# A change to a kernel

A Trainium2 kernel in raw Bass. Each change is traced through the code before it is run; then its result is given, and at the end why.

## The inputs

From the reference program:

~~~python
kernel_name = 'mk_flamingo_gated_d1_seqx_r4_9b02d5'
~~~

The reference program's inputs, by name, type and shape:

~~~text
x: float32 [1, 2048, 256]
ctx_1024: float32 [1, 1601, 256]
g_xattn: float32 [1]
g_ffn: float32 [1]
L0_xattn_ln_l_w: float32 [256]
L0_xattn_ln_l_b: float32 [256]
L0_xattn_ln_c_w: float32 [256]
L0_xattn_ln_c_b: float32 [256]
L0_xattn_Wq: float32 [256, 1024]
L0_xattn_Wkv: float32 [256, 2048]
L0_xattn_Wo: float32 [1024, 256]
L0_xattn_bo: float32 [256]
L0_ffn_w_gate: float32 [768, 256]
L0_ffn_w_up: float32 [768, 256]
L0_ffn_w_down: float32 [256, 768]
~~~

## The kernel

This version passes the check below. Parts that the changes do not touch are left out, as marked.

~~~python
from contextlib import ExitStack
import concourse.bass as bass
from concourse import mybir
ALU = mybir.AluOpType
ACT = mybir.ActivationFunctionType
AX_X = mybir.AxisListType.X
F32 = mybir.dt.float32
F32R = mybir.dt.float32r
I16 = mybir.dt.int16
I32 = mybir.dt.int32
U16T = mybir.dt.uint16
P = 128
N, S, DM = 2048, 1601, 256
H, DH = 16, 64
FF = 768
QB = 32
KT = DM // P
PAIRS = H // 2
NB = 512
NBS = N // NB
# ... lines 21 to 24 left out
HALF = P // 2
KEYS = FULL * P + HALF
CTXW = KEYS + HALF + 1
SB = -(-S // NB)
LN3 = ST + NT
SEGS = PAIRS * NBS
PREP0 = 7
PREP = (4, 5, 0, 1, 2, 3)
ORDER = [(t // NBS, t % NBS) for t in range(SEGS - 2 * NBS)]
ORDER += [(PAIRS - 2, b) for b in range(NBS - 1)] + [(PAIRS - 1, b) for b in range(NBS - 1)]
ORDER += [(PAIRS - 2, NBS - 1), (PAIRS - 1, NBS - 1)]
WT0 = ORDER.index((PAIRS - 1, 0))
TURNED = (2, 0, 1)
WT_AT = {14: [(2, 0)], 15: [(2, 1)], 16: [(2, 2)],
         WT0: [(0, 0), (0, 1)], WT0 + 1: [(0, 2), (1, 0)], WT0 + 2: [(1, 1), (1, 2)]}
WT_ORDER = [key for t in sorted(WT_AT) for key in WT_AT[t]]
ROWS_AT = FULL - 5
ROWS = ((SEGS - 3, FULL - 1), (SEGS - 2, FULL), (SEGS - 1, FULL)) + tuple((SEGS - 1, st) for st in range(ROWS_AT, FULL))
H_NORM_AT = {4: (0,), 5: (1, 2), 6: (3,), 7: (4, 5), 8: (6,), 9: (7,)}
O_BUFS = 6
DENS = [(t, t + 1) for t in range(0, WT0 - 1, 2)] + [(t,) for t in range(WT0 - 1, SEGS - 1)]
E_BUFS = 6
EPS = 1e-5
CLIP = 11.0
EXP_LO, EXP_HI = 1.6701700790245659e-05, 59874.14171519782
MAGIC = 12582912.0
QMAX = 32767.0
ROOT_MAGIC = 1597463007.0
NEWTON = 3
WMAX = 7.0
U16 = 65536.0
FT = FF // P
WBLK = FF // QB
FC = 2 * NB
FCH = FT * N // FC
GROUPS = NT // 2
GI_BUFS = 4
# ... lines 62 to 69 stand in the diff
def cols_of(b):
    return min(NB, KEYS - b * NB)
def steps_of(t):
    return FULL + (t + 1) % 2
def tiles_to(t, st=0):
    return (2 * FULL + 1) * (t // 2) + (FULL + 1) * (t % 2) + st
def by_rows(t, st):
    return (t, st) in ROWS
def sum_order(t):
    tiles = [1] + ([FULL] if t % 2 else []) + list(range(2, FULL)) + ([] if t % 2 else [FULL])
    return [st for st in tiles if not by_rows(t, st)]
def sum_place(t, st):
    return sum_order(t).index(max(st, 1)) + 1
def sums_to(t, n=0):
    return sum(len(sum_order(s)) for s in range(t)) + n
def sums_after(t, st):
    t = t + 1 if st == FULL else t
    return sums_to(t, sum_place(t, st))
def tile_at(g):
    pair, st = divmod(g, 2 * FULL + 1)
    return (2 * pair, st) if st <= FULL else (2 * pair + 1, st - FULL - 1)
class Seg:
    def __init__(self, t0):
        self.t0 = t0
    def count(self, per_segment, c):
        return per_segment * self.t0 + c
    def next(self):
        return Seg(self.t0 + 1)
def ctx_at(t):
    return t if t < 4 else t + 4
def lat_at(t):
    return t + 4 if t < 4 else t + ST
def first_of(p):
    return ORDER.index((p, 0))
def last_of(p):
    return ORDER.index((p, NBS - 1))
def kv_blocks(t):
# ... lines 107 to 113 left out
def rows_turned(i):
    return sum(2 * len(segs) for segs in DENS[:i])
def tile_by_rows(segs):
    return next((st for t, st in ROWS if t == segs[0] and t < SEGS - 1), None)
def rows_landed(i):
    return rows_turned(i) + sum(2 for segs in DENS[:i] if tile_by_rows(segs) is not None)
def dens_whole(i):
    return i + sum(1 for segs in DENS[:i] if tile_by_rows(segs) is not None)
# ... lines 122 to 165 left out
def attention_ffn(nc, x, ctx_rows, g_xattn, g_ffn, ln_l_w, ln_l_b, ln_c_w, ln_c_b,
# ... lines 167 to 170 left out
    with ExitStack() as ctx:
        def sb(name, shape, dt=F32, stack=ctx):
            return stack.enter_context(nc.sbuf_tensor(name, shape, dt))
        def sem(name):
            return ctx.enter_context(nc.semaphore(name))
        xacc = sb("xacc", [P, NT, DM])
        z = sb("z", [P, NT, DM])
# ... lines 178 to 182 left out
        bo_t = sb("bo_t", [P, DM])
# ... lines 184 to 187 left out
        fst = sb("fst", [P, 6, 32])
# ... lines 189 to 193 left out
        wdT = sb("wdT", [P, 2, FT, DM], F32R)
# ... lines 195 to 198 left out
        with ExitStack() as att:
# ... lines 200 to 222 left out
            wo_raw = sb("wo_raw", [P, 2, DM], stack=att)
            wo_g = sb("wo_g", [P, 2, DM], stack=att)
# ... lines 225 to 228 left out
            cblocks = [e_flat[:, 4 * 2 * NB:5 * 2 * NB], acc[:, 1, :, :].rearrange("p h n -> p (h n)"),
                       acc[:, 2, :, :].rearrange("p h n -> p (h n)"), e_flat[:, 5 * 2 * NB:5 * 2 * NB + DM]]
            cblocks = [a.rearrange("p (t d) -> p t d", d=DM) for a in cblocks]
        with ExitStack() as ffn:
            fsc = sb("fsc", [P, 5, 4], stack=ffn)
# ... lines 234 to 236 left out
            gt = sb("gt", [P, FT, N], stack=ffn)
            gi_more = sb("gi_more", [P, 2, 2, NB], I16, stack=ffn)
            with ExitStack() as first:
                hT = sb("hT", [P, 2, KT, N], F32R, stack=first)
                up = sb("up", [P, FT, N], stack=first)
            ui = sb("ui", [P, FT, N], I16, stack=ffn)
            sb("pad2", [P, (2 * KT * N - FT * N // 2)], stack=ffn)
            ohl_rows = sb("ohl_rows", [P, 4, N], F32R, stack=ffn)
            ohl = ohl_rows[:, :, 0:FT * DM].rearrange("p (g i) (f d) -> p g i f d", g=2, f=FT)
            oi = sb("oi", [P, 2, FT, DM], I16, stack=ffn)
        zf = z[:, :, :].rearrange("p t d -> p (t d)")
        hi16 = zf[:, 0:N].bitcast(I16)
        sg = zf[:, 0:2 * FC].rearrange("p (a f n) -> p a f n", a=2, f=2)
        gi = zf[:, 2 * FC:3 * FC].bitcast(I16).rearrange("p (a f n) -> p a f n", a=2, f=2)
        g_signed = zf[:, 2 * FC:2 * FC + FT * NB // 2].bitcast(I16).rearrange("p (f n) -> p f n", f=FT)
        su = zf[:, 3 * FC:4 * FC].bitcast(U16T).rearrange("p (a f n) -> p a f n", a=2, f=2)
        wpiece = [zf[:, FF * n:FF * n + FF] for n in range(5)] + [wdown1[:, :]]
        psum = nc.psum_tensor("ps", [P, 8, NB], F32)
        ps = ctx.enter_context(psum)
        ps_s, ps_o, ps_m = ps[:, 0:4, :], ps[:, 4:6, :], ps[:, 6:8, :]
        sc = ps_s.rearrange("p (a h) n -> p a h n", h=2)
        in_ctx, in_x = [sem(f"in_ctx{b}") for b in range(SB)], [sem(f"in_x{b}") for b in range(NBS)]
        in_ctx_late = sem("in_ctx_late")
        in_cols, in_gates, in_bias, in_w = sem("in_cols"), sem("in_gates"), sem("in_bias"), sem("in_w")
        w_loaded = [sem("w_loaded0"), sem("w_loaded1")]
        ident_zero, ident_done = sem("ident_zero"), sem("ident_done")
        dve_chain = sem("dve_chain")
        ctx_norm, lat_norm, lat_root, lat_pool = sem("ctx_norm"), sem("lat_norm"), sem("lat_root"), sem("lat_pool")
        w_inverse, w_scaled, w_round, w_quant = sem("w_inverse"), sem("w_scaled"), sem("w_round"), sem("w_quant")
        tanh_done, wo_scaled, bias_added, bias_scaled = sem("tanh_done"), sem("wo_scaled"), sem("bias_added"), sem("bias_scaled")
        in_wq, in_wkv = sem("in_wq"), sem("in_wkv")
        kvl_stored, klb_landed, vl_landed, wl_mult, wl_done = sem("kvl_stored"), sem("klb_landed"), sem("vl_landed"), sem("wl_mult"), sem("wl_done")
        el_exp, el_clip, el_stored, el_cols_landed = sem("el_exp"), sem("el_clip"), sem("el_stored"), sem("el_cols_landed")
        ebc_landed, el_spread_landed, den_whole, o_fixed, o_part = sem("ebc_landed"), sem("el_spread_landed"), sem("den_whole"), sem("o_fixed"), sem("o_part")
        job_ready = [sem("job_ready0"), sem("job_ready1")]
        job_taken = [sem("job_taken0"), sem("job_taken1")]
        w_high = sem("w_high")
        halves_done, rows_begun = sem("halves_done"), sem("rows_begun")
        h_stats, h_pow, h_root_pool, half_neg_done = sem("h_stats"), sem("h_pow"), sem("h_root_pool"), sem("half_neg_done")
        last_spread, o_scaled, gi_first = sem("last_spread"), sem("o_scaled"), sem("gi_first")
        scores_ready, exp_done, clip_done, pv_done = sem("scores_ready"), sem("exp_done"), sem("clip_done"), sem("pv_done")
        summed = sem("summed")
        o_half, o_out = sem("o_half"), sem("o_out")
        den_landed, inv_done, inv_stored, inv_landed = sem("den_landed"), sem("inv_done"), sem("inv_stored"), sem("inv_landed")
# ... lines 281 to 286 stand in the diff
        f1_ready, f1_out = sem("f1_ready"), sem("f1_out")
        gi_scalar, peak_gi, peak_sig, peak_su = sem("gi_scalar"), sem("peak_gi"), sem("peak_sig"), sem("peak_su")
        gi_done, sig_done, su_done = sem("gi_done"), sem("sig_done"), sem("su_done")
        gs_done, gq_done, ui_done, o_done = sem("gs_done"), sem("gq_done"), sem("ui_done"), sem("o_done")
        oi_done, o_high, o_low = sem("oi_done"), sem("o_high"), sem("o_low")
        f2_ready, f2_out, stored = sem("f2_ready"), sem("f2_out"), sem("stored")
        block = ctx.enter_context(nc.Block())
        def await_job(eng, key, seg=None):
            eng.wait_ge(job_ready[bank_of(key)], place_of(key, seg) + 1)
        def await_taken(eng, key, seg=None):
            eng.wait_ge(job_taken[bank_of(key)], place_of(key, seg) + 1)
        def await_all_taken(eng, keys, seg=None):
            for bank in range(2):
                mine = [key for key in keys if bank_of(key) == bank]
                if mine:
                    await_taken(eng, max(mine, key=JOBS.get), seg)
        def segments(eng, run):
            for t in range(SEGS):
                run(Seg(t))
        def chunk(a, e):
            f, b = 2 * (e // NBS), e % NBS
            return a[:, f:f + 2, b * NB:(b + 1) * NB]
        def h_piece(j):
            return hi16[:, j * NB:(j + 1) * NB]
        def f1_place(c):
            m, c = divmod(c, FT * NBS)
            return m, c // (2 * NBS) * 2 + c % 2, c // 2 % NBS
        def w_at(m, part, j):
# ... lines 315 to 320 stand in the diff
            return sum(1 for n in range(e + 1) if gi_by_scalar(n) == by_scalar)
        def up_src(e):
            if e < FCH - UP_HELD:
                return chunk(up, e)
            first = (FT * NBS + 2 * e) % 7
            return ps[:, first:first + 2, :]
        def gi_by_scalar(e):
            return e in GI_SCALAR
        @block.sync
        def _(sp):
            def load_ctx(b):
                sp.dma_start(cblocks[b],
                             ctx_rows[0, b * NB:(b + 1) * NB, :].rearrange("(t p) d -> p t d", p=P)).then_inc(in_ctx[b], 16)
            def load_x(b):
                sp.dma_start(xacc[:, 4 * b:4 * b + 4, :],
                             x[0, b * NB:(b + 1) * NB, :].rearrange("(t p) d -> p t d", p=P)).then_inc(in_x[b], 16)
            for half in range(2):
                sp.dma_start(cblocks[0][:, 2 * half:2 * half + 2, :],
                             ctx_rows[0, DM * half:DM * half + DM, :].rearrange("(t p) d -> p t d", p=P)).then_inc((in_ctx[0], in_ctx_late)[half], 16)
            load_x(0)
            for n, a in enumerate((ln_l_w, ln_l_b, ln_c_w, ln_c_b)):
                sp.dma_start(cols[:, n, :], a.rearrange("(k p) -> p k", k=KT), allow_slow_non_contiguous=True).then_inc(in_cols, 16)
            for n, a in enumerate((g_xattn, g_ffn)):
                sp.dma_start(gates[:, n:n + 1], a.rearrange("(a n) -> a n", a=1).to_broadcast([P, 1])).then_inc(in_gates, 16)
            def load_pair(p, parity):
                for n, (w, at) in enumerate(((Wq, 0), (Wkv, 0), (Wkv, H * DH))):
                    sp.dma_start(wst[:, parity, n, :, :],
                                 w[:, bass.ds(P * p + at, P)].rearrange("(k q) n -> q k n", q=P)).then_inc(w_loaded[parity], 16)
                sp.dma_start(wo_raw[:, parity, :], Wo[bass.ds(P * p, P), :]).then_inc(w_loaded[parity], 16)
            load_pair(0, 0)
            load_ctx(1)
            sp.dma_start(bo_t[:, :], bo.rearrange("(a n) -> a n", a=1).to_broadcast([P, DM])).then_inc(in_bias, 16)
            load_ctx(2)
            sp.dma_start(cblocks[SB - 1][0:SLAST, 0, :], ctx_rows[0, (ST - 1) * P:S, :]).then_inc(in_ctx[SB - 1], 16)
            for b in range(1, NBS):
                load_x(b)
            load_pair(1, 1)
# ... lines 358 to 385 left out
            def load_ffn_weights():
                await_taken(sp, ("lT", NBS - 1, 1))
                for n, w in enumerate((w_gate, w_up)):
                    sp.dma_start(zf[:, n * FT * DM:(n + 1) * FT * DM].rearrange("p (t d) -> p t d", d=DM),
# ... lines 390 to 443 left out
        def _(pool):
# ... lines 445 to 461 left out
            def run(seg):
                t0 = seg.t0
                p, b = ORDER[t0]
                if b == 0:
                    pool.wait_ge(w_loaded[p % 2], (p // 2 + 1) * 64)
                    if p >= 2:
                        await_job(pool, ("y", last_of(p - 2), 1), seg)
                    pool.tensor_tensor(wo_g[:, p % 2, :], wo_raw[:, p % 2, :], tg[:, 0:1].to_broadcast([P, DM]),
                                       ALU.mult).then_inc(wo_scaled, 1)
            segments(pool, run)
            def h_roots(turn, first, end):
                a, y, u, m = (lnt[:, j, first:end] for j in range(4))
                n = 6 * turn
                pool.wait_ge(half_neg_done, 1)
                pool.wait_ge(h_stats, turn + 2)
                pool.tensor_scalar(a, mv[:, first:end, 1], 1.0, EPS, ALU.mult, ALU.add).then_inc(h_pow, 1)
                pool.wait_ge(h_pow, n + 1)
                pool.tensor_tensor(y, a, half_neg[:, 0:1].to_broadcast([P, end - first]), ALU.pow).then_inc(h_pow, 1)
                pool.wait_ge(h_pow, n + 2)
                pool.tensor_tensor(u, y, y, ALU.mult).then_inc(h_pow, 1)
                pool.wait_ge(h_pow, n + 3)
                pool.tensor_tensor(u, u, a, ALU.mult).then_inc(h_pow, 1)
                pool.wait_ge(h_pow, n + 4)
                pool.tensor_scalar(u, u, -0.5, 1.5, ALU.mult, ALU.add).then_inc(h_pow, 1)
                pool.wait_ge(h_pow, n + 5)
                pool.tensor_tensor(y, y, u, ALU.mult).then_inc(h_pow, 1)
                pool.wait_ge(h_pow, n + 6)
                pool.tensor_tensor(m, mv[:, first:end, 0], y, ALU.mult).then_inc(h_root_pool, 1)
                pool.wait_ge(h_root_pool, 2 * turn + 1)
                pool.tensor_scalar(m, m, -1.0, 1.0, ALU.mult, ALU.mult).then_inc(h_root_pool, 1)
            h_roots(0, LN3, LN3 + 2 * NBS)
            h_roots(1, LN3 + 2 * NBS, LN3 + 3 * NBS)
            for e in range(FCH):
                pool.wait_ge(sig_done, e + 1)
                if e >= 2:
                    pool.wait_ge(gs_done, e - 1)
                pool.tensor_scalar(su[:, e % 2, :, :], sg[:, e % 2, :, :], U16, 1.0, ALU.mult, ALU.mult).then_inc(su_done, 1)
# ... lines 499 to 504 stand in the diff
            nc.scalar.activation(tg[:, :], gates[:, :], ACT.Tanh).then_inc(tanh_done, 1)
            def take_T(key, dst, n, w):
                k = key[2]
                await_job(act, key)
                nc.scalar.activation(dst[:, k, key[1] * NB:key[1] * NB + w], ps_m[:, bank_of(key), 0:w], ACT.Identity,
                                     bias=cols[:, n + 1, k:k + 1], scale=cols[:, n, k:k + 1]).then_inc(job_taken[bank_of(key)], 1)
            def q_take(seg, t):
                key = ("q", t)
                await_job(act, key, seg)
                nc.scalar.copy(qb[:, t % 2, :], ps_m[:, bank_of(key), :]).then_inc(job_taken[bank_of(key)], 1)
            def k_take(seg, p, b):
                key, w = ("k", p, b), cols_of(b)
                await_job(act, key, seg)
                nc.scalar.copy(kb[p % 2][:, b * NB:b * NB + w], ps_m[:, bank_of(key), 0:w]).then_inc(job_taken[bank_of(key)], 1)
            def v_take(seg, p, b):
                key = ("v", p, b)
                await_job(act, key, seg)
                if b < SB - 1:
                    nc.scalar.copy(vb[:, p % 2, 4 * b:4 * b + 4, :],
                                   ps_m[:, bank_of(key), :].rearrange("p (t n) -> p t n", n=P)).then_inc(job_taken[bank_of(key)], 1)
                else:
                    nc.scalar.copy(vb[:, p % 2, FULL, :], ps_m[:, bank_of(key), 0:P]).then_inc(job_taken[bank_of(key)], 1)
            def ctx_take(b):
                for k in range(KT):
                    take_T(("cT", b, k), ctxT, 2, min(NB, CTXW - b * NB))
            def lat_take(b):
                for k in range(KT):
                    take_T(("lT", b, k), latT, 0, NB)
            act.wait_ge(in_cols, 64)
            ctx_take(0)
            k_take(None, 0, 0)
            lat_take(0)
            v_take(None, 0, 0)
            q_take(None, 0)
            def w_take(m, j):
                key = ("wT", m, j)
# ... lines 541 to 552 left out
            def h_normalise(t):
                n = LN3 + t
                nc.scalar.activation(z[:, t, :], xacc[:, t, :], ACT.Identity,
                                     bias=lnt[:, 3, n:n + 1], scale=lnt[:, 1, n:n + 1]).then_inc(h_norm, 1)
# ... lines 557 to 571 left out
            def el_take():
# ... lines 573 to 575 left out
                nc.scalar.activation(el_one[:, :], ps_m[:, bank_of(key), :], ACT.Exp,
                                     scale=float(DH) ** -0.5).then_inc(job_taken[bank_of(key)], 1)
            def run(seg):
                t0 = seg.t0
                for st in range(steps_of(t0)):
# ... lines 581 to 591 left out
                    nc.scalar.activation(e_buf[:, g % E_BUFS, :, :], sc[:, g % 2, :, :], ACT.Exp,
                                         scale=float(DH) ** -0.5).then_inc(exp_done, 1)
# ... lines 594 to 643 left out
            for j in range(KT * NBS):
                k, b = j % KT, j // KT
                if k == 0:
                    act.wait_ge(hT_ready, max(j, 6) + 1)
                    nc.scalar.activation(h_piece(j), ps[:, j, :], ACT.Copy, scale=fsc[:, 0, 2:3]).then_inc(h_int_a, 1)
                act.wait_ge((h_int_a, h_int_v)[k], b + 1)
                nc.scalar.copy(hT[:, 0, k, b * NB:(b + 1) * NB], h_piece(j)).then_inc(h_high, 1)
            half = FT * NBS
            def f1_take(c):
                m, f, b = f1_place(c)
                act.wait_ge(f1_ready, c + 1)
                if c == FT * NBS - 1:
                    act.wait_ge(last_top, 1)
                nc.scalar.copy((gt, up)[m][:, f, b * NB:(b + 1) * NB], ps[:, c % 7, :]).then_inc(f1_out, 1)
            for c in range(half):
                f1_take(c)
            for e in range(FCH):
                if e == 0:
                    act.wait_ge(scale_done, 2)
                    act.wait_ge(h_low, KT * NBS)
                    nc.scalar.activation(gi_at(1), chunk(gt, 1), ACT.Copy, scale=fsc[:, 1, 2:3]).then_inc(gi_scalar, 1)
                if e >= 2:
                    act.wait_ge(su_done, e - 1)
                if gi_by_scalar(e):
                    act.wait_ge(gi_scalar, gi_count(e, True))
                else:
                    act.wait_ge(gi_done, gi_count(e, False))
                nc.scalar.activation(sg[:, e % 2, :, :], gi_at(e), ACT.Sigmoid, scale=fsc[:, 1, 1:2]).then_inc(sig_done, 1)
                if e == 1:
                    act.wait_ge(peak_gi, 1)
                    nc.scalar.activation(peak[:, 1:2], peak_i[:, :], ACT.Sigmoid, scale=fsc[:, 1, 1:2]).then_inc(peak_sig, 1)
                if e < FCH - UP_HELD:
                    f1_take(half + 2 * e)
                    f1_take(half + 2 * e + 1)
                if e and gi_by_scalar(e + 1):
                    if e + 1 >= GI_BUFS:
                        act.wait_ge(gs_done, e + 2 - GI_BUFS)
                    nc.scalar.activation(gi_at(e + 1), chunk(gt, e + 1), ACT.Copy,
                                         scale=fsc[:, 1, 2:3]).then_inc(gi_scalar, 1)
# ... lines 683 to 697 stand in the diff
                    e = BY_BLOCK[SIGNED + n // 2]
                    ins = nc.scalar.activation(chunk(ui, e), up_src(e), ACT.Copy, scale=fsc[:, 2, 2:3])
                ins.then_inc(signed_done, 1)
            for m in range(2):
                act.wait_ge(oi_done, m + 1)
                nc.scalar.copy(ohl[:, 0, 0, :, P * m:P * m + P], oi[:, 0, :, P * m:P * m + P]).then_inc(o_high, 1)
            for g in range(1, GROUPS):
                act.wait_ge(oi_done, g + 2)
                if g >= 2:
                    act.wait_ge(f2_ready, g - 1)
                nc.scalar.copy(ohl[:, g % 2, 0, :, :], oi[:, g % 2, :, :]).then_inc(o_high, 1)
                for n in SIGNED_AT.get(g, ()):
                    signed_integers(n)
        @block.vector
        def _(dve):
            chain = [0]
            def link(ins):
                chain[0] += 1
                ins.then_inc(dve_chain, 1)
                dve.wait_ge(dve_chain, chain[0])
            def moments(at, src, ready=None, done=None):
                for n, a in enumerate(src):
                    if ready and n in ready:
                        dve.wait_ge(*ready[n])
                    ins = dve.bn_stats(stats[0:a.shape[0], at + n, :], a)
                link(ins)
                for n, a in enumerate(src):
                    ins = dve.bn_aggr(mv[0:a.shape[0], at + n, :], stats[0:a.shape[0], at + n, :])
                if done is not None:
                    ins.then_inc(done, 1)
                else:
                    link(ins)
            def inverse_root(*spans):
                for first, end, c1, c0 in spans:
                    ins = dve.tensor_scalar(lnt[:, 0, first:end], mv[:, first:end, 1], c1, c0, ALU.mult, ALU.add)
                link(ins)
                a, y, u = (lnt[:, j, spans[0][0]:spans[-1][1]] for j in range(3))
                link(dve.tensor_scalar(y.bitcast(I32), a.bitcast(I32), -0.5, ROOT_MAGIC, ALU.mult, ALU.add))
# ... lines 736 to 744 left out
            def top(dst, src):
                return dve.tensor_reduce(dst, src, AX_X, ALU.max, apply_absolute_value=True)
            def root_step(first, end, k, c1=1.0, c0=EPS):
# ... lines 748 to 751 left out
                elif k == 1:
                    ins = dve.tensor_scalar(y.bitcast(I32), a.bitcast(I32), -0.5, ROOT_MAGIC, ALU.mult, ALU.add)
                elif k == 2 + 3 * NEWTON:
# ... lines 755 to 757 left out
                elif k % 3 == 2:
                    ins = dve.tensor_tensor(u, y, y, ALU.mult)
                elif k % 3 == 0:
# ... lines 761 to 767 left out
            def h_tops(b):
                dve.wait_ge(h_norm, 4 * b + 4)
                top(fst[:, 0, 2 * b:2 * b + 2],
# ... lines 771 to 821 left out
            def w_scales(n):
# ... lines 823 to 825 left out
                link(top(wsc[:, w, 0, :], blocks))
# ... lines 827 to 832 left out
            def w_low(m, j):
                key = ("wT", m, j)
                dve.wait_ge(w_high, WT_ORDER.index((m, j)) + 1)
# ... lines 836 to 870 left out
            def add_bias(b):
# ... lines 872 to 874 left out
                dve.tensor_tensor(rows, rows, bo_t[:, :].unsqueeze(1).to_broadcast([P, 4, DM]), ALU.add).then_inc(bias_added, 1)
# ... lines 876 to 892 left out
            def scale_out(seg, t):
# ... lines 894 to 896 left out
                dve.tensor_tensor(oT[:, t % O_BUFS, :], oT[:, t % O_BUFS, :], rden[:, DENS[i].index(t), :], ALU.mult).then_inc(norm_done, 1)
# ... lines 898 to 910 left out
            def add_y(seg, t, half):
# ... lines 912 to 917 left out
                dve.tensor_tensor(dst, ps_m[:, bank_of(key), :].rearrange("p (t d) -> p t d", d=DM), dst,
                                  ALU.add).then_inc(job_taken[bank_of(key)], 1)
            def run(seg):
                t0 = seg.t0
                for st in range(steps_of(t0)):
# ... lines 923 to 930 left out
                    elif st == 0 and t0 % 2 and not by_rows(t0 - 1, FULL):
                        add_shared(t0 - 1)
                    elif st == 0 and t0 and t0 % 2 == 0 and not by_rows(t0 - 1, FULL - 1):
                        add_e(Seg(t0 - 1), FULL - 1)
                    elif st == 1 and t0:
# ... lines 936 to 942 left out
                    if st == (2 if kv_blocks(t0) else 1):
                        for t in scaled_in(t0):
                            add_last_key(t, DENS[turn_of(t)].index(t))
# ... lines 946 to 962 left out
                    if st == 2 and PREP0 <= t0 < PREP0 + 3 * len(PREP):
# ... lines 964 to 966 left out
                        elif third == 1:
# ... lines 968 to 997 left out
            for half in range(2):
                dst = xacc[:, n + 2 * half:n + 2 * half + 2, :]
                dve.wait_ge(y_last_ready, half + 1)
                dve.tensor_tensor(dst, ps[:, 2 * half:2 * half + 2, 0:DM], dst, ALU.add).then_inc(y_last_taken, 1)
# ... lines 1002 to 1006 left out
            top(fst[:, 0, 2 * NBS - 1:2 * NBS], z[:, n + 2:n + 4, :].rearrange("p t d -> p (t d)"))
            dve.wait_ge(h_norm, NT - 2)
            top(fst[:, 0, 2 * NBS - 2:2 * NBS - 1], z[:, n:n + 2, :].rearrange("p t d -> p (t d)")).then_inc(h_top, 1)
            def scale_of(n, w, pieces, turn, between=None):
                top(fsc[:, n:n + w, 0], fst[:, n:n + w, 0:pieces]).then_inc(col_ready, 1)
# ... lines 1012 to 1015 left out
                scale, inverse = fsc[:, n:n + w, 1], fsc[:, n:n + w, 2]
                link(top(most, ps[:, 7, 0:P * w].rearrange("p (w q) -> p w q", q=P)))
                link(dve.scalar_tensor_tensor(out=raw, in0=most, scalar=1.0 / QMAX, in1=real, op0=ALU.mult, op1=ALU.mult))
                link(dve.tensor_scalar(scale, raw, 1e-12, None, ALU.max))
                link(dve.reciprocal(inverse, scale))
# ... lines 1021 to 1024 left out
            def h_integers(j):
                dve.wait_ge(hT_ready, max(j, 6) + 1)
                dve.tensor_scalar(h_piece(j), ps[:, j, :], fsc[:, 0, 2:3], None, ALU.mult).then_inc(h_int_v, 1)
            h_integers(1)
            link(dve.tensor_scalar(pre[:, 1:3], pre[:, 1:3], fsc[:, 0, 1:2], None, ALU.mult))
# ... lines 1030 to 1037 left out
            def up_top(e):
                if e < FCH - UP_HELD:
                    return f1_top(1, e)
                dve.wait_ge(f1_ready, pieces + 2 * e + 2)
                return top(fst[:, 2, 2 * e:2 * e + 2], up_src(e))
            def f1_top(m, e):
                dve.wait_ge(f1_out, pieces * m + 2 * e + 2)
                return top(fst[:, 1 + m, 2 * e:2 * e + 2], chunk((gt, up)[m], e))
            def gate_peak(e):
                return dve.tensor_reduce(fst[:, 5, 2 * e:2 * e + 2], chunk(gt, e), AX_X, ALU.max)
            def gate_integers(e):
                if e >= GI_BUFS:
                    dve.wait_ge(gs_done, e + 1 - GI_BUFS)
                dve.tensor_scalar(gi_at(e), chunk(gt, e), fsc[:, 1, 2:3], None, ALU.mult).then_inc(gi_done, 1)
            dve.memset(fst[:, 3, :], 0.0)
            dve.memset(fst[:, 4, :], 0.0)
            for e in range(FCH - 1):
                f1_top(0, e)
                if 0 < e < FCH - 2:
                    gate_peak(e - 1)
            _, f, b = f1_place(pieces - 2)
            dve.wait_ge(f1_out, pieces - 1)
            top(fst[:, 1, pieces - 2:pieces - 1], gt[:, f, b * NB:b * NB + NB])
            dve.wait_ge(f1_ready, pieces)
            top(fst[:, 1, pieces - 1:pieces], ps[:, (pieces - 1) % 7, :]).then_inc(last_top, 1)
            dve.wait_ge(last_top, 1)
            scale_of(1, 1, pieces, 1, lambda: gate_peak(FCH - 3))
            link(dve.tensor_scalar(pre[:, 3:4], fsc[:, 1, 1:2], 1.0 / U16, None, ALU.mult))
            gate_integers(0)
            gate_peak(FCH - 2)
            dve.wait_ge(f1_out, pieces)
            link(gate_peak(FCH - 1))
            link(dve.tensor_reduce(peak[:, 0:1], fst[:, 5, 0:pieces], AX_X, ALU.max))
            dve.tensor_scalar(peak_i[:, :], peak[:, 0:1], fsc[:, 1, 2:3], None, ALU.mult).then_inc(peak_gi, 1)
            for e in range(FCH):
                dve.wait_ge(su_done, e + 1)
                dve.tensor_tensor_reduce(chunk(gt, e), gi_at(e), su[:, e % 2, :, :], -1.0, 0.0, ALU.mult, ALU.max,
                                         fst[:, 3, e:e + 1]).then_inc(gs_done, 1)
                if 2 <= e < FCH - 3 and not gi_by_scalar(e + 3):
                    gate_integers(e + 3)
                if e == 2:
                    dve.wait_ge(peak_gi, 1)
                    dve.wait_ge(peak_su, 1)
                    dve.tensor_tensor(fst[:, 3, FCH:FCH + 1], peak_i[:, :], peak_u[:, :], ALU.mult)
                ins = up_top(e)
                if e < 2 and not gi_by_scalar(e + 3):
                    gate_integers(e + 3)
            dve.wait_ge(gs_done, FCH)
# ... lines 1086 to 1109 stand in the diff
                                          op0=ALU.mult, op1=ALU.mult))
            def out_integers(g, r0=0, r1=DM):
                if g >= 2:
                    dve.wait_ge(o_high, g)
                    dve.wait_ge(o_low, g - 1)
                if DM * g >= NB * LATE:
                    dve.wait_ge(signed_done, FT)
                    n0 = DM * g - NB * LATE
# ... lines 1118 to 1124 stand in the diff
                dve.wait_ge(oi_done, g + 2)
                dve.tensor_tensor(ohl[:, g % 2, 1, :, :], oi[:, g % 2, :, :], ohl[:, g % 2, 0, :, :].bitcast(F32),
                                  ALU.subtract).then_inc(o_low, 1)
            def result(g):
                dve.wait_ge(f2_ready, g + 1)
                if g >= GROUPS // 2:
                    dve.wait_ge(oi_done, GROUPS + 1)
                dve.scalar_tensor_tensor(out=z[:, 2 * g:2 * g + 2, :], in0=ps[:, g % 4, :].rearrange("p (t d) -> p t d", d=DM),
                                         scalar=fsc[:, 4, 3:4], in1=xacc[:, 2 * g:2 * g + 2, :],
                                         op0=ALU.mult, op1=ALU.add).then_inc(f2_out, 1)
            def last_result(m):
                g = GROUPS - 1
                dve.wait_ge(f2_ready, g + 1 + m)
                dve.scalar_tensor_tensor(out=z[:, 2 * g + m, :], in0=ps[:, (g + m) % 4, 0:DM], scalar=fsc[:, 4, 3:4],
                                         in1=xacc[:, 2 * g + m, :], op0=ALU.mult, op1=ALU.add).then_inc(f2_out, 1)
            for m in range(2):
                out_integers(0, P * m, P * m + P)
            for g in range(GROUPS):
                if g + 1 < GROUPS:
                    out_integers(g + 1)
                out_low(g)
                if g >= 2:
                    result(g - 2)
            result(GROUPS - 2)
            last_result(0)
            last_result(1)
        @block.tensor
        def _(pe):
            def bank_free(key, seg=None):
                n = place_of(key, seg)
                if JOBS[key] >= 2:
                    pe.wait_ge(job_taken[bank_of(key)], n)
                return ps_m[:, bank_of(key), :]
            def transposes(key, tiles, apart=P):
                bank = bank_free(key)
                for i, (r, src) in enumerate(tiles):
                    ins = pe.transpose(bank[:, apart * i:apart * i + r], src, ident[0:r, 0:r])
# ... lines 1162 to 1235 left out
            def y_job(seg, t, half):
# ... lines 1237 to 1241 left out
                for m in range(2):
                    n0 = P * (2 * half + m)
                    for part in y_parts(t):
                        ins = pe.matmul(bank[:, DM * m:DM * m + DM], oT[:, part % O_BUFS, n0:n0 + P], wo_g[:, ORDER[part][0] % 2, :],
                                        start=(part == y_parts(t)[0]), stop=(part == t))
                ins.then_inc(job_ready[bank_of(key)], 1)
            def y_last(t, q, last):
                ins = pe.matmul(ps[:, q, 0:DM], oT[:, t % O_BUFS, P * q:P * q + P], wo_g[:, ORDER[t][0] % 2, :], start=not last, stop=last)
                if last and q % 2:
# ... lines 1251 to 1362 left out
            def w_transposes(key):
                _, m, j = key
                pe.wait_ge(w_quant, 2 * TURNED.index(m) + 2)
                tiles = []
                for n in range(4 * j, 4 * j + 4):
                    if m < 2:
                        k, f = n // FT, n % FT
                        at = DM * (FT * m + f) + P * k
# ... lines 1371 to 1375 left out
            def run(seg):
                t0 = seg.t0
                steps = steps_of(t0)
                for st in range(steps):
                    if st + 2 < steps:
                        scores(seg, st + 2)
                    elif t0 + 1 < SEGS:
# ... lines 1383 to 1386 left out
                    for key in [k for at, k in segment_jobs(t0) if at == st]:
# ... lines 1388 to 1390 left out
                        elif kind == "q":
                            q_job(seg, t0 + 1, loaded(ORDER[t0 + 1][0], seg))
                        elif kind == "k":
                            k_job(seg, key[1], key[2], loaded(key[1], seg))
                        elif kind == "v":
                            v_job(seg, key[1], key[2], loaded(key[1], seg))
                        elif kind == "y":
                            y_job(seg, key[1], key[2])
                        elif kind == "cT":
                            ctx_transpose(key[1], key[2])
                        elif kind == "lT":
                            lat_transpose(key[1], key[2])
                        elif kind == "kvl":
                            kvl_job()
                        elif kind == "el":
# ... lines 1406 to 1439 left out
            def spread_max(n, w, turn):
# ... lines 1441 to 1443 left out
                for j in range(w):
                    ins = pe.matmul(ps[:, 7, P * j:P * j + P], fsc[:, n + j, 0:1].to_broadcast([P, P]), ident[:, :],
                                    start=True, stop=True)
                ins.then_inc(spread_ready, 1)
            def split(out_ap, lhs, rhs, first, last):
                for n, (i, j) in enumerate(((0, 0), (0, 1), (1, 0))):
                    ins = pe.matmul(out_ap, lhs(i), rhs(j), start=(first and n == 0), stop=(last and n == 2))
# ... lines 1451 to 1461 left out
                if b == NBS - 1:
                    pe.wait_ge(h_tail, 2)
                for i in range(4):
                    ins = pe.transpose(ps[:, j, P * i:P * i + P], z[:, 4 * b + i, P * k:P * k + P], ident[:, :])
                ins.then_inc(hT_ready, 1)
            pe.wait_ge(h_int_a, 1)
            keep_clock(0, 5)
            half = FT * NBS
            def first_gates():
                for c in range(2):
                    pe.wait_ge((h_int_a, h_int_v)[c], 1)
                for k in range(KT):
                    pe.wait_ge(h_high, k + 1)
                    for c in range(2):
                        for i in range(2):
                            pe.matmul(ps[:, c, :], wgu[:, 0, i, k, P * c:P * c + P], hT[:, 0, k, 0:NB], start=(k == 0 and i == 0), stop=False)
                pe.wait_ge(h_low, KT)
                for c in range(2):
                    for k in range(KT):
                        ins = pe.matmul(ps[:, c, :], wgu[:, 0, 0, k, P * c:P * c + P], hT[:, 1, k, 0:NB], start=False, stop=(k == KT - 1))
                    ins.then_inc(f1_ready, 1)
            first_gates()
            for c in range(2, 2 * half):
                m, f, b = f1_place(c)
                if c < 2 * NBS and c % 2 == 0:
                    pe.wait_ge(h_low, KT * b + KT)
                if c < 7:
                    pe.wait_ge((h_int_a, h_int_v)[c % 2], c // 2 + 1)
                else:
                    pe.wait_ge(f1_out, c - 6)
                for k in range(KT):
                    ins = split(ps[:, c % 7, :], lambda i: wgu[:, m, i, k, P * f:P * f + P],
                                lambda j: hT[:, j, k, b * NB:(b + 1) * NB], k == 0, k == KT - 1)
                ins.then_inc(f1_ready, 1)
                if c == half:
                    spread_max(1, 1, 1)
# ... lines 1498 to 1504 stand in the diff
            def down(out_ap, g, m, i, weights, first, last):
                for f in range(FT):
                    for n, j in enumerate(weights):
                        ins = pe.matmul(out_ap, ohl[:, g % 2, i, f, P * m:P * m + P], wdT[:, j, f, :],
                                        start=(first and f == 0 and n == 0), stop=(last and f == FT - 1 and n == len(weights) - 1))
                return ins
            for g in range(GROUPS):
                bank = [ps[:, g % 4, DM * m:DM * m + DM] for m in range(2)]
                if g >= 4:
                    pe.wait_ge(f2_out, g - 3)
                if g == 0:
                    for m in range(2):
                        pe.wait_ge(o_high, m + 1)
                        down(bank[m], g, m, 0, (0, 1), m == 0, False)
                    pe.wait_ge(o_low, 1)
                    for m in range(2):
                        ins = down(bank[m], g, m, 1, (0,), False, m == 1)
                    ins.then_inc(f2_ready, 1)
                    continue
                pe.wait_ge(o_low, g + 1)
                if g == GROUPS - 1:
                    bank[1] = ps[:, (g + 1) % 4, 0:DM]
                for m in range(2):
                    if g == GROUPS - 1 and m == 1:
                        pe.wait_ge(f2_out, g - 2)
                    down(bank[m], g, m, 0, (0, 1), True, False)
                    ins = down(bank[m], g, m, 1, (0,), False, True)
                    if g == GROUPS - 1 and m == 0:
                        ins.then_inc(f2_ready, 1)
                ins.then_inc(f2_ready, 1)
_INS = ['x', 'ctx_1024', 'g_xattn', 'g_ffn', 'L0_xattn_ln_l_w', 'L0_xattn_ln_l_b', 'L0_xattn_ln_c_w', 'L0_xattn_ln_c_b',
        'L0_xattn_Wq', 'L0_xattn_Wkv', 'L0_xattn_Wo', 'L0_xattn_bo', 'L0_ffn_w_gate', 'L0_ffn_w_up', 'L0_ffn_w_down']
def kernel(**inputs):
    import numpy as _np
    import concourse.bacc as _bacc
    from concourse import mybir as _mybir
# ... lines 1541 to 1547 left out
    args.append(nc.dram_tensor("out_0_dram", (1, N, DM), F32, kind="ExternalOutput").ap())
# ... lines 1549 to 1551 left out
~~~

## The check

Each version is built for the chip and then run in the instruction-level simulator with its race detector on. The run must end, and the outputs must be finite and agree with the reference within bounds. A version can fail by a data race, a semaphore race, a deadlock, NaN or inf, wrong values, a read of memory that it has not written, or a refusal by the build. The simulator fills memory that was never written with NaN and refuses most reads of bytes that still belong to an earlier tile.

## Change 1, to the kernel above

~~~diff
--- before.py
+++ after.py
@@ -62,8 +62,12 @@
 GI_SCALAR = (1, 2, 5, 7, 9, 10, 11)
 UP_HELD = 3
 LATE = NBS - 1
-BY_BLOCK = [e for e in range(FCH) if e % NBS != LATE] + [e for e in range(FCH) if e % NBS == LATE]
+BY_BLOCK = [1, 0, 2, 5, 4, 6, 8, 9, 10] + [e for e in range(FCH) if e % NBS == LATE]
 SIGNED = FCH - FCH // NBS
+GI_VECTOR = (0, 2, 3)
+POOL_BLOCK = 0
+BY_POOL = (1, 4, 6)
+POOL_TOP_AT = {3: 1, 7: 4, 9: 6}
 SIGNED_AT = {2: (0, 1, 2), 3: (3, 4), 4: (5,)}
 def rows_of(st):
     return P if st < ST - 1 else SLAST
@@ -281,6 +285,7 @@
         norm_done = sem("norm_done")
         y_last_ready, y_last_taken = sem("y_last_ready"), sem("y_last_taken")
         h_tail, signed_done, last_top = sem("h_tail"), sem("signed_done"), sem("last_top")
+        p_done = sem("p_done")
         h_norm, h_root, h_top, hT_ready, h_int_a, h_int_v, h_high, h_low = sem("h_norm"), sem("h_root"), sem("h_top"), sem("hT_ready"), sem("h_int_a"), sem("h_int_v"), sem("h_high"), sem("h_low")
         col_ready, spread_ready = sem("col_ready"), sem("spread_ready")
         scale_done = sem("scale_done")
@@ -315,6 +320,13 @@
             if m == 2:
                 return wdT[:, part, :, :].rearrange("p f d -> p (f d)")[:, j * NB:(j + 1) * NB]
             return wgu[:, m, part, :, :].rearrange("p k f -> p (k f)")[:, j * NB:(j + 1) * NB]
+        def gq_count(n):
+            return n + 1 - sum(1 for v in GI_VECTOR if v <= n)
+        def product_taken(eng, n):
+            if n in BY_POOL:
+                eng.wait_ge(p_done, BY_POOL.index(n) + 1)
+            elif n >= 0:
+                eng.wait_ge(o_done, n + 1 - sum(1 for v in BY_POOL if v < n))
         def gi_at(e):
             return (gi, gi_more)[e % GI_BUFS // 2][:, e % 2, :, :]
         def gi_count(e, by_scalar):
@@ -499,6 +511,11 @@
                 if e == 1:
                     pool.wait_ge(peak_sig, 1)
                     pool.tensor_scalar(peak_u[:, :], peak[:, 1:2], U16, 1.0, ALU.mult, ALU.mult).then_inc(peak_su, 1)
+            for n in BY_POOL:
+                e = BY_BLOCK[n]
+                pool.wait_ge(gq_done, gq_count(n))
+                pool.wait_ge(ui_done, n + 1)
+                pool.tensor_tensor(chunk(gt, e).bitcast(I32), chunk(gt, e).bitcast(I32), chunk(up, e).bitcast(I32), ALU.mult).then_inc(p_done, 1)
         @block.scalar
         def _(act):
             act.wait_ge(in_gates, 32)
@@ -683,15 +700,16 @@
             act.wait_ge(scale_done, 3)
             for n, e in enumerate(BY_BLOCK):
                 form = ACT.Copy if n < SIGNED else ACT.Abs
-                nc.scalar.activation(chunk(ui, e), up_src(e), form, scale=fsc[:, 2, 2:3]).then_inc(ui_done, 1)
-                if n == 0:
+                u_int = chunk(up, e).bitcast(I32) if n in BY_POOL else chunk(ui, e)
+                nc.scalar.activation(u_int, up_src(e), form, scale=fsc[:, 2, 2:3]).then_inc(ui_done, 1)
+                if n in GI_VECTOR:
                     continue
-                if n >= GI_BUFS:
-                    act.wait_ge(o_done, n + 1 - GI_BUFS)
-                nc.scalar.activation(gi_at(n), chunk(gt, e), form, scale=fsc[:, 3, 2:3]).then_inc(gq_done, 1)
+                product_taken(act, n - GI_BUFS)
+                g_int = chunk(gt, e).bitcast(I32) if n in BY_POOL else gi_at(n)
+                nc.scalar.activation(g_int, chunk(gt, e), form, scale=fsc[:, 3, 2:3]).then_inc(gq_done, 1)
             def signed_integers(n):
                 f = n // 2 * 2
-                act.wait_ge(o_done, FCH)
+                act.wait_ge(o_done, FCH - len(BY_POOL))
                 if n % 2 == 0:
                     ins = nc.scalar.activation(g_signed[:, f:f + 2, :], chunk(gt, BY_BLOCK[SIGNED + n // 2]), ACT.Copy, scale=fsc[:, 3, 2:3])
                 else:
@@ -1086,24 +1104,37 @@
             link(ins)
             scale_of(2, 2, pieces, 2)
             link(dve.tensor_tensor(pre[:, 4:5], fsc[:, 3, 1:2], fsc[:, 2, 1:2], ALU.mult))
-            dve.tensor_scalar(gi_at(0), chunk(gt, 0), fsc[:, 3, 2:3], None, ALU.mult).then_inc(gi_first, 1)
+            def product_gates(n):
+                product_taken(dve, n - GI_BUFS)
+                dve.tensor_scalar(gi_at(n), chunk(gt, BY_BLOCK[n]), fsc[:, 3, 2:3], None, ALU.mult).then_inc(gi_first, 1)
+            product_gates(0)
             for n, e in enumerate(BY_BLOCK):
-                if n == 0:
-                    dve.wait_ge(gi_first, 1)
-                else:
-                    dve.wait_ge(gq_done, n)
-                dve.wait_ge(ui_done, n + 1)
-                if n < SIGNED:
+                if n not in BY_POOL:
+                    if n in GI_VECTOR:
+                        dve.wait_ge(gi_first, GI_VECTOR.index(n) + 1)
+                    else:
+                        dve.wait_ge(gq_done, gq_count(n))
+                    dve.wait_ge(ui_done, n + 1)
+                if n in BY_POOL:
+                    pass
+                elif n < SIGNED:
                     dve.tensor_tensor(chunk(gt, e), gi_at(n), chunk(ui, e), ALU.mult).then_inc(o_done, 1)
                 else:
-                    dve.wait_ge(o_done, n - 1)
+                    product_taken(dve, n - 2)
                     dve.tensor_tensor_reduce(sg[:, n % 2, :, :], gi_at(n), chunk(ui, e), 1.0, 0.0, ALU.mult, ALU.max,
                                              fst[:, 4, 2 * e:2 * e + 1]).then_inc(o_done, 1)
-                if 1 <= n <= SIGNED:
+                if n + 1 in GI_VECTOR:
+                    product_gates(n + 1)
+                if 1 <= n <= SIGNED and n - 1 not in BY_POOL:
                     last = BY_BLOCK[n - 1]
-                    dve.wait_ge(o_done, n)
+                    product_taken(dve, n - 1)
                     ins = top(fst[:, 4, 2 * last:2 * last + 2], chunk(gt, last))
-            dve.wait_ge(o_done, FCH)
+                if n in POOL_TOP_AT:
+                    m = POOL_TOP_AT[n]
+                    last = BY_BLOCK[m]
+                    product_taken(dve, m)
+                    ins = top(fst[:, 4, 2 * last:2 * last + 2], chunk(gt, last).bitcast(I32))
+            dve.wait_ge(o_done, FCH - len(BY_POOL))
             link(ins)
             scale_of(4, 1, pieces, 3)
             link(dve.scalar_tensor_tensor(out=fsc[:, 4, 3:4], in0=fsc[:, 4, 1:2], scalar=-1.0, in1=tg[:, 1:2],
@@ -1118,7 +1149,8 @@
                     dve.scalar_tensor_tensor(out=oi[:, g % 2, :, :], in0=g_signed[:, :, n0:n0 + DM], scalar=fsc[:, 4, 2:3],
                                              in1=ui[:, :, DM * g:DM * g + DM], op0=ALU.mult, op1=ALU.mult).then_inc(oi_done, 1)
                     return
-                dve.tensor_scalar(oi[:, g % 2, :, r0:r1], gt[:, :, DM * g + r0:DM * g + r1], fsc[:, 4, 2:3], None,
+                products = gt.bitcast(I32) if NB * POOL_BLOCK <= DM * g < NB * (POOL_BLOCK + 1) else gt
+                dve.tensor_scalar(oi[:, g % 2, :, r0:r1], products[:, :, DM * g + r0:DM * g + r1], fsc[:, 4, 2:3], None,
                                   ALU.mult).then_inc(oi_done, 1)
             def out_low(g):
                 dve.wait_ge(o_high, g + 2)
@@ -1498,7 +1530,7 @@
             keep_clock(7, 12)
             for turn, n, w in ((2, 2, 2), (3, 4, 1)):
                 if turn == 3:
-                    pe.wait_ge(o_done, FCH - 1)
+                    pe.wait_ge(o_done, FCH - 1 - len(BY_POOL))
                     keep_clock(6, 3)
                 spread_max(n, w, turn)
             keep_clock(6, 6)
~~~

### Trace

1. The diff, hunk by hunk.
 - Constants: `BY_BLOCK` becomes [1,0,2,5,4,6,8,9,10,3,7,11]. `GI_VECTOR`, `POOL_BLOCK`, `BY_POOL` and `POOL_TOP_AT` are new.
 - Semaphore `p_done` and helpers `gq_count` and `product_taken` are new.
 - Pool gains three int32 products, written in place over chunks of `gt`.
 - ScalarE writes int32 in place in `up` and `gt` for n = 1, 4, 6, and skips the gate integers for n = 0, 2, 3. Its waits and the threshold in `signed_integers` change.
 - VectorE gains `product_gates`, skips three products, and moves three tops.
 - `out_integers` reads `gt` as int32 for block 0.
 - PE's `o_done` threshold becomes 8.

2. Sizes and coverage. `FT` = 6, so `FCH` = 12·1024/1024 = 12, `NBS` = 4 and `SIGNED` = 9. The new list still holds all of 0..11, with 3, 7, 11 last. `BY_BLOCK[1]`, `[4]`, `[6]` are chunks 0, 4, 8, each with e % 4 = 0, so together they are columns 0..511 of all six f rows. `NB * POOL_BLOCK <= DM * g < NB * (POOL_BLOCK + 1)` holds for g = 0 and 1, which are columns 0..511. The int32 view therefore covers exactly the Pool-written chunks. Chunk 8 is below 12−3 = 9, so its source lies in `up`, not in PSUM, and Pool meets no PSUM operand.

3. Counts. `gq_done` rises for n = 1,4,5,6,7,8,9,10,11. `gq_count` gives 1 at n=1, 2 at n=4, 3 at n=5, 4 at n=6, 5 at n=7, 7 at n=9 and 9 at n=11; all match. `o_done` rises for n = 0,2,3,5,7,8,9,10,11. `product_taken` asks 1 for n=0, 2 for n=2, 3 for n=3, 4 for n=5, 5 for n=7, 6 for n=8 and 7 for n=9; all match. The total is 9 = `FCH - len(BY_POOL)`. PE's threshold of 8 is product 10, the same place as before. `p_done` reaches 3.

4. Is any gate slot overwritten too early, now that Pool products bypass the slots?
 - VectorE fills slots 0, 2, 3 for n = 0, 2, 3. Their gate-phase users finished before `dve.wait_ge(gs_done, FCH)`.
 - ScalarE at n=5 fills slot 1 after `scale_done` 3, whose last earlier user was the gate phase.
 - At n=7 (slot 3) the wait is `o_done` ≥ 3, which is product 3.
 - At n=8 (slot 0) the wait is only `p_done` ≥ 2, which is Pool's product for n=4, not product 0. But at n=4 ScalarE already executed `product_taken(act, 0)`, `o_done` ≥ 1, and at n=6 `o_done` ≥ 2.
 - At n=10 (slot 2) the wait is `p_done` ≥ 3; product 2 was covered by the wait at n=6.
 - At n=9 the wait is `o_done` ≥ 4 (product 5, slot 1), and at n=11 it is ≥ 5 (product 7, slot 3).

5. Is Pool ordered behind ScalarE's in-place writes? For n=1 it waits `gq_done` ≥ 1 and `ui_done` ≥ 2, which are the increments of those two writes. For n=4 it waits 2 and 5, and for n=6 it waits 4 and 7. No other engine raises these semaphores. Earlier VectorE reads of `up` and `gt` precede `scale_done` 3. The product has equal input and output partitions, so each Q7 core stays inside its own sixteen.

6. VectorE run.
 - n=0: `product_gates(0)` reads chunk 1 and raises `gi_first` to 1; the product waits for 1 and `ui_done` 1.
 - n=1: no product; gates for 2 are made; top of chunk 1 after `o_done` ≥ 1.
 - n=2: waits `gi_first` ≥ 2; gates for 3.
 - n=3: waits 3; top of product 2; then `p_done` ≥ 1 and the int32 top of chunk 0.
 - n=7: int32 top of chunk 4 after `p_done` ≥ 2.
 - n=9: `product_taken(dve, 7)`, the top of product 8, then `p_done` ≥ 3 and the top of chunk 8.
 - n=11: `product_taken(dve, 9)` protects `sg` slot 1; n=10 writes slot 0.
 Tops exist for 0,2,3,5,7,8 and 1,4,6, so all nine are covered. `link(ins)` attaches to the last top, after every other top in VectorE's FIFO; the last `o_done` wait covers the fused maxima.

7. Can the three engines lock? ScalarE n=4 needs product 0, which needs only `ui_done` 1. ScalarE n=7 needs product 3, which needs `ui_done` 4. ScalarE n=8 needs Pool n=4, fed by ScalarE n=4. ScalarE n=9 needs product 5, behind VectorE's `p_done` ≥ 1, fed at n=1. ScalarE n=10 needs Pool n=6, fed at n=6. ScalarE n=11 needs product 7, which needs `gq_done` 5 and `ui_done` 8. Every wait looks backwards. Pool reaches its loop after the twelve `su` chunks, which VectorE needs for `scale_done` 3 anyway.

8. Aliasing. `ui` plus `pad2` is 24576 + 8192 = 32768 bytes, the size of `hT`. So `ohl_rows` covers `up` rows 0..3, and `oi` (6144 bytes) covers row 4, columns 0..1535. Pool reads row 4, columns 0..511 in its n=6 product. Could `oi` land on it first? `product_taken(dve, 6)` at n=9 precedes every `out_integers`, and ScalarE's `ohl` writes follow `oi_done`. The chunks of `ui` now left unwritten are columns 0..511, while `out_integers` reads `ui` only from column 1536. `g_signed` covers the gate slots and part of `su`; `o_done` ≥ 9 covers all slot readers, since Pool reads none of the slots.

9. Values. Each integer is at most 32767, so a product is at most about 1.0737e9, below 2^31. The Trainium skill's GPSIMD page promises exact 32-bit integers for add and leaves other ordinary elementwise work in fp32. If multiply goes through fp32, the result carries one 24-bit rounding, as the former fp32 store did. If it is native, the later conversion on VectorE rounds it once. Both give a usable product for the maximum and the requantisation. The top reads int32 data through the int32 view, not bit patterns as floats, and so does `out_integers`. The signed chunks 3, 7, 11 keep fp32 gates.

10. Legality. Int32 operands in SBUF are four-byte aligned. Int32 input to `tensor_scalar` with a float result scale is an ordinary converted stream. `gt.bitcast(I32)` is called on the tensor itself, whereas the printed lines bitcast slices; whether the handle accepts it is not shown. Int32 multiply on Pool and an int32 absolute reduce are likewise not shown refused. `p_done` adds one semaphore, with roughly a hundred declared against the 256 on the core, of which some are reserved.

11. Weighing. No fault follows from the printed lines. The riskiest access is ScalarE's refill of slot 0 at n=8 behind a Pool-only wait; `product_taken(act, n - GI_BUFS)` at n=4, already passed, closes it. The residual doubt is a builder refusal of the handle bitcast or of an int32 form. The forecast is that the version should pass.

Verdict before the run: it passes the check (chance of passing: 84 in 100).

### Result

The version passed the check. It also gave the right result on a Trainium2 chip.

## Why change 1 passed

A near version deadlocked:

~~~text
DeadlockException: Deadlock detected!
simulate(): machine quiescent with 29 timeline(s) still parked — deadlock:
  core 0 I-11809: parked on SemWait { wait: SyncWait { sync_type: semaphore, id: 201, ant_name: Some("o_done"), wait_mode: sem_ge_imm, wait_value: Some(11), wait_reg: None }, receive_overhead_ns: 29 }
  core 0 I-12138: parked on SemWait { wait: SyncWait { sync_type: semaphore, id: 96, ant_name: Some("barrier_Pool_Activation_PE_DVE_SP_gather"), wait_mode: sem_ge_imm, wait_value: Some(4), wait_reg: None }, receive_overhead_ns: 8 }
[cut]
~~~

From that version to this one:

~~~diff
--- before.py
+++ after.py
@@ -701,9 +701,11 @@
             for n, e in enumerate(BY_BLOCK):
                 form = ACT.Copy if n < SIGNED else ACT.Abs
-                nc.scalar.activation(chunk(ui, e), up_src(e), form, scale=fsc[:, 2, 2:3]).then_inc(ui_done, 1)
+                u_int = chunk(up, e).bitcast(I32) if n in BY_POOL else chunk(ui, e)
+                nc.scalar.activation(u_int, up_src(e), form, scale=fsc[:, 2, 2:3]).then_inc(ui_done, 1)
                 if n in GI_VECTOR:
                     continue
                 product_taken(act, n - GI_BUFS)
-                nc.scalar.activation(gi_at(n), chunk(gt, e), form, scale=fsc[:, 3, 2:3]).then_inc(gq_done, 1)
+                g_int = chunk(gt, e).bitcast(I32) if n in BY_POOL else gi_at(n)
+                nc.scalar.activation(g_int, chunk(gt, e), form, scale=fsc[:, 3, 2:3]).then_inc(gq_done, 1)
             def signed_integers(n):
                 f = n // 2 * 2
@@ -1529,5 +1531,5 @@
             for turn, n, w in ((2, 2, 2), (3, 4, 1)):
                 if turn == 3:
-                    pe.wait_ge(o_done, FCH - 1)
+                    pe.wait_ge(o_done, FCH - 1 - len(BY_POOL))
                     keep_clock(6, 3)
                 spread_max(n, w, turn)
~~~

The change moves three of the twelve products to Pool. They raise `p_done`, so `o_done` ends at 12 − 3 = 9, and every old `o_done` threshold had to be recounted.

The easiest one to miss is on another engine. PE waits before `spread_max(4, 1, 3)`, and `pe.wait_ge(o_done, FCH - 1 - len(BY_POOL))` asks for 8, the increment of n = 10, which is reached.

The near version kept `pe.wait_ge(o_done, FCH - 1)`. Its message shows I-11809 parked on `o_done` with `wait_value: Some(11)`, two above the final 9. The message names no engine, but this is the only wait for 11 in the lines that differ. PE then likely never raises `spread_ready` for the last scale, and the rest stays parked.

The rule is plain counting from the code: a `wait_ge` above what the increments add up to never ends. The count does not depend on the simulator, so a chip would hang too (not run).

The other differing hunk cannot cause this, because its increments are the same. Without `u_int` and `g_int`, Pool would multiply float bit patterns as int32, giving wrong values; that was not run alone.

The trace in hindsight. Step 3 decided it: nine increments of `o_done`, and a PE threshold of 8 at n = 10. Step 5 covers the in-place integers that Pool reads.

Step 8 is false in "`g_signed` covers the gate slots": it spans floats 2048 to 3583 of `zf`, hence slots 0 and 1 and part of `su`, while slots 2 and 3 lie in `gi_more`. Its conclusion stands.

Step 11 ranked the slot 0 refill as riskiest; the near run shows the PE threshold as the fragile place, which step 3 had already closed.

The result settles step 10: the build accepts `gt.bitcast(I32)`, the Pool int32 multiply and the int32 absolute maximum. It shows step 9's products are good enough, on the chip as well, but not which rounding path Pool takes.

To carry over. When some of a loop's products move to another engine and another semaphore, recount the old semaphore's final value and compare it with every remaining wait on it, those on engines outside the loop included.
